# The step of the Vector engine's main loop at which the next band's patches are normalised

A Trainium2 kernel in raw Bass, reviewed for correctness before it was run.

## The reference

~~~python
import numpy as np
import jax
import jax.numpy as jnp
def _softmax(x, axis=-1):
    return jax.nn.softmax(x, axis=axis)
def _gelu(x):
    return jax.nn.gelu(x, approximate=True)
def _silu(x):
    return jax.nn.silu(x)
def _sigmoid(x):
    return jax.nn.sigmoid(x)
def _layernorm(x, axis=-1, eps=1e-05):
    m = jnp.mean(x, axis=axis, keepdims=True)
    v = jnp.var(x, axis=axis, keepdims=True)
    return (x - m) / jnp.sqrt(v + eps)
def _scatter_add(tgt, idx, src, axis=0):
    return tgt.at[idx].add(src)
def _segment_sum(src, seg, n):
    return jax.ops.segment_sum(src, seg, n)
kernel_name = 'mk_conv_preact_d1_conv_nchw128_r2_94fca1'
def setup_inputs(seed: int=0):
    np.random.seed(seed)
    _w = jnp.asarray
    def _rec_inputs():
        import jax
        import jax.numpy as jnp
        _gk = jax.random.key(seed)
        x = -0.000125 + 0.9999 * jax.random.normal(jax.random.fold_in(_gk, 1), (4, 64, 128, 128), jnp.float32)
        return x
    x = _rec_inputs()
    def _L0_conv_setup():
        import jax, jax.numpy as jnp
        import numpy as np
        import math
        B, DIM, H, W = (4, 64, 128, 128)
        HEADS, WS = (4, 8)
        C = DIM // HEADS
        HW = WS * WS
        def _forward(x, w_qkv, b_qkv, w_dw, b_dw, temperature, w_mlp, b_mlp, w_proj, b_proj):
            b, _, h, w = x.shape
            qkv = jnp.einsum('bchw,oc->bohw', x, w_qkv) + b_qkv[None, :, None, None]
            qkv = jax.lax.conv_general_dilated(qkv, w_dw, window_strides=(1, 1), padding=((1, 1), (1, 1)), feature_group_count=3 * DIM, dimension_numbers=('NCHW', 'OIHW', 'NCHW')) + b_dw[None, :, None, None]
            pad_h = (WS - h % WS) % WS
            pad_w = (WS - w % WS) % WS
            qkv = jnp.pad(qkv, ((0, 0), (0, 0), (0, pad_h), (0, pad_w)))
            Hx, Wx = (h + pad_h, w + pad_w)
            h1, w1 = (Hx // WS, Wx // WS)
            qkv = qkv.reshape(b, 3, HEADS, C, h1, WS, w1, WS)
            qkv = qkv.transpose(1, 0, 4, 6, 2, 3, 5, 7).reshape(3, b * h1 * w1, HEADS, C, HW)
            q, k, v = (qkv[0], qkv[1], qkv[2])
            attn = jnp.einsum('nhcx,nhdx->nhcd', q, k) * temperature[None]
            attn = jax.nn.softmax(attn, axis=-1)
            out = jnp.einsum('nhcd,nhdx->nhcx', attn, v)
            gate = jax.nn.gelu(jnp.einsum('nhcx,yx->nhcy', v, w_mlp) + b_mlp, approximate=False)
            out = out * gate
            out = out.reshape(b, h1, w1, HEADS, C, WS, WS)
            out = out.transpose(0, 3, 4, 1, 5, 2, 6).reshape(b, DIM, Hx, Wx)
            out = out[:, :, :h, :w]
            out = jnp.einsum('bchw,oc->bohw', out, w_proj) + b_proj[None, :, None, None]
            return out
        key = jax.random.key(seed)
        ks = jax.random.split(key, 9)
        s = 0.05
        return {'x': jax.random.normal(ks[0], (B, DIM, H, W), jnp.float32), 'w_qkv': jax.random.normal(ks[1], (3 * DIM, DIM), jnp.float32) * s, 'b_qkv': jax.random.normal(ks[2], (3 * DIM,), jnp.float32) * s, 'w_dw': jax.random.normal(ks[3], (3 * DIM, 1, 3, 3), jnp.float32) * s, 'b_dw': jax.random.normal(ks[4], (3 * DIM,), jnp.float32) * s, 'temperature': jnp.ones((HEADS, 1, 1), jnp.float32) / math.sqrt(DIM), 'w_mlp': jax.random.normal(ks[5], (HW, HW), jnp.float32) * s, 'b_mlp': jax.random.normal(ks[6], (HW,), jnp.float32) * s, 'w_proj': jax.random.normal(ks[7], (DIM, DIM), jnp.float32) * s, 'b_proj': jax.random.normal(ks[8], (DIM,), jnp.float32) * s}
    _L0_conv_all = _L0_conv_setup()
    _L0_conv_in = {k: v for k, v in _L0_conv_all.items() if k in ('w_qkv', 'b_qkv', 'w_dw', 'b_dw', 'temperature', 'w_mlp', 'b_mlp', 'w_proj', 'b_proj')}
    del _L0_conv_all
    return {'x': x, 'L0_conv_w_qkv': _L0_conv_in['w_qkv'], 'L0_conv_b_qkv': _L0_conv_in['b_qkv'], 'L0_conv_w_dw': _L0_conv_in['w_dw'], 'L0_conv_b_dw': _L0_conv_in['b_dw'], 'L0_conv_temperature': _L0_conv_in['temperature'], 'L0_conv_w_mlp': _L0_conv_in['w_mlp'], 'L0_conv_b_mlp': _L0_conv_in['b_mlp'], 'L0_conv_w_proj': _L0_conv_in['w_proj'], 'L0_conv_b_proj': _L0_conv_in['b_proj']}
def reference(x, L0_conv_w_qkv, L0_conv_b_qkv, L0_conv_w_dw, L0_conv_b_dw, L0_conv_temperature, L0_conv_w_mlp, L0_conv_b_mlp, L0_conv_w_proj, L0_conv_b_proj):
    import jax
    import jax.numpy as jnp
    def _L0_conv_ref(x, w_qkv, b_qkv, w_dw, b_dw, temperature, w_mlp, b_mlp, w_proj, b_proj):
        import jax, jax.numpy as jnp
        import numpy as np
        import math
        B, DIM, H, W = (4, 64, 128, 128)
        HEADS, WS = (4, 8)
        C = DIM // HEADS
        HW = WS * WS
        def _forward(x, w_qkv, b_qkv, w_dw, b_dw, temperature, w_mlp, b_mlp, w_proj, b_proj):
            b, _, h, w = x.shape
            qkv = jnp.einsum('bchw,oc->bohw', x, w_qkv) + b_qkv[None, :, None, None]
            qkv = jax.lax.conv_general_dilated(qkv, w_dw, window_strides=(1, 1), padding=((1, 1), (1, 1)), feature_group_count=3 * DIM, dimension_numbers=('NCHW', 'OIHW', 'NCHW')) + b_dw[None, :, None, None]
            pad_h = (WS - h % WS) % WS
            pad_w = (WS - w % WS) % WS
            qkv = jnp.pad(qkv, ((0, 0), (0, 0), (0, pad_h), (0, pad_w)))
            Hx, Wx = (h + pad_h, w + pad_w)
            h1, w1 = (Hx // WS, Wx // WS)
            qkv = qkv.reshape(b, 3, HEADS, C, h1, WS, w1, WS)
            qkv = qkv.transpose(1, 0, 4, 6, 2, 3, 5, 7).reshape(3, b * h1 * w1, HEADS, C, HW)
            q, k, v = (qkv[0], qkv[1], qkv[2])
            attn = jnp.einsum('nhcx,nhdx->nhcd', q, k) * temperature[None]
            attn = jax.nn.softmax(attn, axis=-1)
            out = jnp.einsum('nhcd,nhdx->nhcx', attn, v)
            gate = jax.nn.gelu(jnp.einsum('nhcx,yx->nhcy', v, w_mlp) + b_mlp, approximate=False)
            out = out * gate
            out = out.reshape(b, h1, w1, HEADS, C, WS, WS)
            out = out.transpose(0, 3, 4, 1, 5, 2, 6).reshape(b, DIM, Hx, Wx)
            out = out[:, :, :h, :w]
            out = jnp.einsum('bchw,oc->bohw', out, w_proj) + b_proj[None, :, None, None]
            return out
        return _forward(x, w_qkv, b_qkv, w_dw, b_dw, temperature, w_mlp, b_mlp, w_proj, b_proj)
    def _gn(v, G=32, eps=1e-05):
        B_, C_, H_, W_ = v.shape
        g = v.reshape(B_, G, C_ // G, H_, W_)
        m = jnp.mean(g, axis=(2, 3, 4), keepdims=True)
        s = jnp.var(g, axis=(2, 3, 4), keepdims=True)
        return ((g - m) / jnp.sqrt(s + eps)).reshape(v.shape)
    def _ln_c(v, eps=1e-06):
        m = jnp.mean(v, axis=1, keepdims=True)
        s = jnp.var(v, axis=1, keepdims=True)
        return (v - m) / jnp.sqrt(s + eps)
    def _ln_t(v, eps=1e-05):
        m = jnp.mean(v, axis=-1, keepdims=True)
        s = jnp.var(v, axis=-1, keepdims=True)
        return (v - m) / jnp.sqrt(s + eps)
    def _to_tokens(v):
        B_, C_, H_, W_ = v.shape
        return v.reshape(B_, C_, H_ * W_).transpose(0, 2, 1)
    def _from_tokens(t, like):
        B_, C_, H_, W_ = like.shape
        return t.transpose(0, 2, 1).reshape(B_, C_, H_, W_)
    x = x + _L0_conv_ref(_gn(x), L0_conv_w_qkv, L0_conv_b_qkv, L0_conv_w_dw, L0_conv_b_dw, L0_conv_temperature, L0_conv_w_mlp, L0_conv_b_mlp, L0_conv_w_proj, L0_conv_b_proj)
    return x
_drawn_inputs = setup_inputs
def setup_inputs(seed=0):
    import zlib
    import numpy as np
    out = dict(_drawn_inputs(seed))
    spreads = {'L0_conv_temperature': (0.125, 0.6)}
    factors = {'L0_conv_w_qkv': 8.0,
     'L0_conv_b_qkv': 8.0,
     'L0_conv_w_dw': 8.0,
     'L0_conv_b_dw': 8.0,
     'L0_conv_w_mlp': 8.0,
     'L0_conv_b_mlp': 8.0,
     'L0_conv_w_proj': 8.0,
     'L0_conv_b_proj': 64.0}
    for name, (base, spread) in spreads.items():
        noise = np.random.default_rng([zlib.crc32(name.encode()), seed]).standard_normal(out[name].shape)
        drawn = base * np.exp(spread * noise) if base else spread * noise
        out[name] = jnp.asarray(drawn.astype(out[name].dtype))
    for name, factor in factors.items():
        out[name] = (out[name] * factor).astype(out[name].dtype)
    return out
~~~

## The kernel before

This version passed the check below.

~~~python
from contextlib import ExitStack
import numpy as np
import concourse.bass as bass
from concourse import mybir
ALU = mybir.AluOpType
ACT = mybir.ActivationFunctionType
F32 = mybir.dt.float32
AX_X = mybir.AxisListType.X
B, C, H, W = 4, 64, 128, 128
HEADS, WS = 4, 8
HW = WS * WS
QKV = 3 * C
P = 2 * C
PAIRS = B // 2
TAPS = 9
EPS = 1e-5
BAND = 2 * WS
BANDS = H // BAND
CHUNKS = PAIRS * BANDS
COLS = W // WS
HALF = C // 2
NW = 4 * COLS
BATCH = 4
BATCHES = COLS // BATCH
STEPS = CHUNKS * BATCHES
PATCH = WS + 2
NPATCH = PATCH * PATCH
EDGES = 9
K = NPATCH + EDGES
FIXED = 3
WIDE = 2 * BATCH
STAT_ROWS = 512 // W
STATS = H // STAT_ROWS
SPLIT = 16
EDGE_CHUNKS = (1, BANDS - 1, BANDS, BANDS + 1, CHUNKS - 1)
NEG = -3.0e38
TAP_ROWS = 32
PX = 4
def units():
    order = [("build", n) for n in range(HW // PX)] + [("mean", 0), ("var", 0)]
    order += [("mix", 0, g) for g in range(COLS)] + [("dw", 0, v) for v in range(3 * HALF // SPLIT)]
    for i in range(STEPS):
        order += fillers(i)
    return {name: at for at, name in enumerate(order)}
def fillers(i):
    n, a = i // BATCHES + 1, i % BATCHES
    if n == CHUNKS:
        return []
    if a < 2:
        fill = [("mix", n, g) for g in range(8 * a, 8 * a + 8)]
    else:
        fill = [("dw", n, v) for v in range(3 * (a - 2), 3 * (a - 2) + 3)]
    if (n, a) == (BANDS - 1, 1):
        fill += [("mean", 1)]
    if (n, a) == (BANDS - 1, 2):
        fill += [("var", 1)]
    return fill
def build(nc, x, taps, hot, edges, weights, out):
    with ExitStack() as ctx:
        def sb(name, shape, dt=F32):
            return ctx.enter_context(nc.sbuf_tensor(name, shape, dt))
        def psum(name, shape):
            return ctx.enter_context(nc.psum_tensor(name, shape, F32))
        def sem(name):
            return ctx.enter_context(nc.semaphore(name))
        z = sb("z", [P, QKV, NW])
        dw = sb("dw", [P, QKV, HW])
        qkv = sb("qkv", [P, 2, 3, NW, HALF])
        staged = sb("staged", [P, 2, BAND, W])
        T = sb("T", [P, BAND + 2, W + 2])
        patches = sb("patches", [P, 2, COLS, NPATCH])
        seen = sb("seen", [P, 2, BAND // 2, W])
        scores = sb("scores", [P, WIDE, C])
        probs_t = sb("probs_t", [P, WIDE, C])
        v_t = sb("v_t", [P, BATCH * P])
        gate = sb("gate", [P, 2, BATCH, HW])
        mixed = sb("mixed", [P, 2, BATCH, HW])
        neg_max = sb("neg_max", [P, WIDE])
        total = sb("total", [P, WIDE])
        inv_total = sb("inv_total", [P, WIDE])
        stats = sb("stats", [P, STATS, 6])
        mean_var = sb("mean_var", [P, 2])
        small = sb("small", [P, 8])
        zeros = sb("zeros", [P, 2 * (BAND + 2)])
        norm = sb("norm", [P, PAIRS, 2])
        sizes = (P, P, HW, 2 * P, QKV, C, HW, 1)
        consts = sb("consts", [P, sum(sizes)])
        at = [sum(sizes[:n]) for n in range(len(sizes) + 1)]
        ident, group_mean, mlp, proj, w1, other_head, b_mlp, b_proj = (
            consts[:, at[n]:at[n + 1]] for n in range(len(sizes)))
        tap_w = sb("tap_w", [P, 3, QKV])
        hot_b = z[0:TAP_ROWS].rearrange("p c w -> p (c w)")[:, 0:HW * K].rearrange("p (x k) -> p x k", k=K)
        loaded = qkv[:].rearrange("p a k w c -> p (a k w c)").rearrange("p (r w) -> p r w", w=W)
        first = [loaded[:, n * BAND:(n + 1) * BAND] for n in range(6)] + [staged[:, n] for n in range(2)]
        work = [psum("work0", [P, 2, 512]), psum("work1", [P, 2, 512])]
        pair_ps = psum("pair_ps", [P, 2, 512])
        turn_ps, proj_ps = pair_ps[:, 0], pair_ps[:, 1]
        score_ps = psum("score_ps", [P, 2, 512])
        gate_ps = score_ps[:, :, BATCH * C:]
        x_in = [sem(f"x_in{n}") for n in range(BANDS)]
        consts_in = sem("consts_in")
        taps_in = sem("taps_in")
        edges_in = sem("edges_in")
        t_in = sem("t_in")
        seen_in = [sem("seen_in0"), sem("seen_in1")]
        staged_in = [sem("staged_in0"), sem("staged_in1")]
        stored = [sem("stored0"), sem("stored1")]
        zeroed = sem("zeroed")
        taps_ready = sem("taps_ready")
        full = [sem("full0"), sem("full1")]
        free = [sem("free0"), sem("free1")]
        chain = sem("chain")
        first_copied = sem("first_copied")
        aggregated = sem("aggregated")
        centred = sem("centred")
        deviated = sem("deviated")
        seen_done = sem("seen_done")
        patches_ready = sem("patches_ready")
        gate_done = sem("gate_done")
        scores_done = sem("scores_done")
        v_t_done = sem("v_t_done")
        mix_done = sem("mix_done")
        proj_done = sem("proj_done")
        masked = sem("masked")
        max_ready = sem("max_ready")
        shifted = sem("shifted")
        exp_ready = sem("exp_ready")
        total_ready = sem("total_ready")
        inv_ready = sem("inv_ready")
        probs_ready = sem("probs_ready")
        probs_t_ready = sem("probs_t_ready")
        v_t_ready = sem("v_t_ready")
        gate_biased = sem("gate_biased")
        gate_ready = sem("gate_ready")
        table_loaded = sem("table_loaded")
        mixed_ready = sem("mixed_ready")
        out_ready = sem("out_ready")
        number = units()
        halves = x.rearrange("(j b) c h w -> j (b c) h w", j=PAIRS)
        bands = out.rearrange("(j b) c h w -> j (b c) h w", j=PAIRS)
        def wait_full(engine, unit):
            engine.wait_ge(full[number[unit] % 2], number[unit] // 2 + 1)
        def wait_free(engine, unit):
            engine.wait_ge(free[number[unit] % 2], number[unit] // 2 + 1)
        def buffer(unit):
            return number[unit] % 2
        def band_rows(n):
            top = (n % BANDS) * BAND - 1
            return max(top, 0), min(top + BAND + 2, H), max(-top, 0)
        def evacuate_mix(engine, copy, n, g):
            unit = ("mix", n, g)
            wait_full(engine, unit)
            copy(z[0:NPATCH, :, 4 * g:4 * g + 4].rearrange("p c (b t) -> p c b t", t=2),
                 work[buffer(unit)][0:NPATCH, :, 0:2 * QKV].rearrange("p t (b c) -> p c b t", b=2)
                 ).then_inc(free[buffer(unit)], 1)
        def evacuate_dw(engine, copy, n, v):
            unit = ("dw", n, v)
            if n > 1:
                engine.wait_ge(v_t_done, (n - 1) * BATCHES)
            wait_full(engine, unit)
            kind, at = kind_of(v)
            copy(qkv[:, n % 2, kind, :, at:at + SPLIT],
                 work[buffer(unit)][:].rearrange("p a (c w) -> p w (a c)", w=NW)
                 ).then_inc(free[buffer(unit)], 1)
        def kind_of(v):
            return (2, 0, 1)[v // (HALF // SPLIT)], v % (HALF // SPLIT) * SPLIT
        block = ctx.enter_context(nc.Block())
        @block.sync
        def _(sp):
            def load_t(n):
                sp.wait_ge(patches_ready, n)
                lo, hi, to = band_rows(n)
                sp.dma_start(T[:, to:to + hi - lo, 1:1 + W], halves[n // BANDS, :, lo:hi, :]).then_inc(t_in, 16)
            def prefill(n):
                if n < 2:
                    sp.wait_ge(seen_done, 2 * BANDS)
                else:
                    sp.wait_ge(stored[n % 2], (n // 2) * 16)
                rows = slice((n % BANDS) * BAND, (n % BANDS + 1) * BAND)
                sp.dma_start(staged[:, n % 2], halves[n // BANDS, :, rows, :]).then_inc(staged_in[n % 2], 16)
            def load_seen(h):
                if h >= 2:
                    sp.wait_ge(seen_done, 2 * BANDS + h - 1)
                rows = slice(h * (BAND // 2), (h + 1) * (BAND // 2))
                sp.dma_start(seen[:, h % 2], halves[1, :, rows, :]).then_inc(seen_in[h % 2], 16)
            def mark_edges(n):
                wait_full(sp, ("dw", n - 1, 5))
                which = 0 if n % BANDS == 0 else 2 if n % BANDS == BANDS - 1 else 1
                sp.dma_start(z[NPATCH + FIXED:K].rearrange("p c w -> p (c w)"),
                             edges[which, FIXED:]).then_inc(edges_in, 16)
            def store(n):
                sp.wait_ge(out_ready, (n + 1) * BATCHES)
                rows = slice((n % BANDS) * BAND, (n % BANDS + 1) * BAND)
                sp.dma_start(bands[n // BANDS, :, rows, :], staged[:, n % 2]).then_inc(stored[n % 2], 16)
            for n in range(BANDS):
                sp.dma_start(first[n], halves[0, :, n * BAND:(n + 1) * BAND, :]).then_inc(x_in[n], 16)
            prefill(0)
            prefill(1)
            load_t(1)
            load_seen(0)
            load_seen(1)
            for n in range(CHUNKS):
                if n + 1 in EDGE_CHUNKS:
                    mark_edges(n + 1)
                if n < 4:
                    load_seen(4 * n + 2)
                if n:
                    store(n - 1)
                    if n + 1 < CHUNKS:
                        prefill(n + 1)
                if n < 4:
                    load_seen(4 * n + 3)
                if n + 2 < CHUNKS:
                    load_t(n + 2)
                if n < 3:
                    load_seen(4 * n + 4)
                    load_seen(4 * n + 5)
            last = CHUNKS - 1
            for a in range(BATCHES):
                sp.wait_ge(out_ready, last * BATCHES + a + 1)
                columns = slice(a * BATCH * WS, (a + 1) * BATCH * WS)
                sp.dma_start(bands[PAIRS - 1, :, H - BAND:H, columns],
                             staged[:, last % 2, :, columns]).then_inc(stored[last % 2], 16)
            sp.wait_ge(stored[0], 16 * (CHUNKS // 2))
            sp.wait_ge(stored[1], 16 * (CHUNKS // 2 - 1 + BATCHES))
        @block.gpsimd
        def _(pool):
            nc.gpsimd.memset(zeros[:], 0.0).then_inc(zeroed, 1)
        @block.scalar
        def _(act):
            act.dma_start(tap_w[0:TAP_ROWS], taps).then_inc(taps_in, 16)
            act.dma_start(hot_b, hot).then_inc(taps_in, 16)
            act.dma_start(consts[:], weights).then_inc(consts_in, 16)
            act.dma_start(z[NPATCH:K].rearrange("p c w -> p (c w)"), edges[0]).then_inc(edges_in, 16)
            def copy(to, of):
                return nc.scalar.activation(to, of, ACT.Copy)
            def evacuate_build(n):
                unit = ("build", n)
                wait_full(act, unit)
                copy(dw[0:K, :, n * PX:(n + 1) * PX].rearrange("p c (a x) -> p a x c", a=2),
                     work[buffer(unit)][0:K, :, 0:2 * QKV].rearrange("p a (x c) -> p a x c", x=2)
                     ).then_inc(free[buffer(unit)], 1)
            def deviation(pair):
                wait_free(act, ("var", pair))
                nc.scalar.activation(small[:, 3:4], small[:, 2:3], ACT.Sqrt).then_inc(deviated, 1)
            def exponent(i):
                act.wait_ge(shifted, i + 1)
                nc.scalar.activation(scores[:], scores[:], ACT.Exp).then_inc(exp_ready, 1)
            def v_up(i):
                act.wait_ge(v_t_done, i + 1)
                if i:
                    act.wait_ge(mix_done, i)
                nc.scalar.activation(v_t[:], turn_ps, ACT.Copy).then_inc(v_t_ready, 1)
            def gelu(i):
                act.wait_ge(gate_biased, i + 1)
                nc.scalar.activation(gate[:], gate[:], ACT.Gelu).then_inc(gate_ready, 1)
                if i:
                    act.wait_ge(table_loaded, i)
                nc.scalar.activation(small[:, 7:8], zeros[:, 0:1], ACT.Exp).then_inc(table_loaded, 1)
            for n in range(HW // PX):
                evacuate_build(n)
            act.wait_ge(x_in[0], 16)
            act.wait_ge(x_in[1], 16)
            copy(T[:, 1:, 1:1 + W], loaded[:, 0:BAND + 1]).then_inc(first_copied, 1)
            deviation(0)
            act.wait_ge(zeroed, 1)
            for g in range(0, COLS, 2):
                evacuate_mix(act, copy, 0, g)
            for v in range(0, 6, 2):
                evacuate_dw(act, copy, 0, v)
            for i in range(STEPS):
                n, a = i // BATCHES + 1, i % BATCHES
                more = n < CHUNKS
                if more and a < 2:
                    evacuate_mix(act, copy, n, 8 * a)
                    evacuate_mix(act, copy, n, 8 * a + 1)
                if more and a >= 2:
                    evacuate_dw(act, copy, n, 3 * a - 6)
                exponent(i)
                if a >= 2:
                    gelu(i)
                if more and a < 2:
                    evacuate_mix(act, copy, n, 8 * a + 2)
                    evacuate_mix(act, copy, n, 8 * a + 3)
                if more and a >= 2:
                    evacuate_dw(act, copy, n, 3 * a - 5)
                v_up(i)
                if more and a < 2:
                    evacuate_mix(act, copy, n, 8 * a + 4)
                if (n, a) == (BANDS - 1, 3):
                    deviation(1)
                if a < 2:
                    gelu(i)
        @block.vector
        def _(dve):
            links = [0]
            def copy(to, of):
                return nc.vector.tensor_copy(to, of)
            def link(ins):
                links[0] += 1
                ins.then_inc(chain, 1)
                dve.wait_ge(chain, links[0])
            def aggregate(pair):
                dve.wait_ge(seen_done, 2 * BANDS * (pair + 1))
                nc.vector.bn_aggr(mean_var[:], stats[:].rearrange("p n k -> p (n k)")).then_inc(aggregated, 1)
            def centre(pair):
                unit = ("mean", pair)
                wait_full(dve, unit)
                mean = norm[:, pair, 0:1]
                nc.vector.tensor_copy(mean, work[buffer(unit)][:, 0, 0:1]).then_inc(free[buffer(unit)], 1)
                wait_free(dve, unit)
                link(nc.vector.tensor_tensor(small[:, 0:1], mean_var[:, 0:1], mean, ALU.subtract))
                nc.vector.scalar_tensor_tensor(small[:, 1:2], small[:, 0:1], small[:, 0:1], mean_var[:, 1:2],
                                               op0=ALU.mult, op1=ALU.add).then_inc(centred, 1)
            def variance(pair):
                unit = ("var", pair)
                wait_full(dve, unit)
                nc.vector.tensor_scalar(small[:, 2:3], work[buffer(unit)][:, 0, 0:1], EPS, None,
                                        ALU.add).then_inc(free[buffer(unit)], 1)
            def normaliser(pair):
                dve.wait_ge(deviated, pair + 1)
                link(nc.vector.reciprocal(small[:, 4:5], small[:, 3:4]))
                link(nc.vector.scalar_tensor_tensor(small[:, 5:6], small[:, 4:5], small[:, 4:5], small[:, 2:3],
                                                    op0=ALU.mult, op1=ALU.mult))
                link(nc.vector.tensor_scalar(small[:, 5:6], small[:, 5:6], -0.5, 1.5, ALU.mult, ALU.add))
                link(nc.vector.tensor_tensor(norm[:, pair, 1:2], small[:, 4:5], small[:, 5:6], ALU.mult))
            def pad(edge, pair):
                size = edge.shape[1] * edge.shape[2]
                over = zeros[:, 0:size] if size <= 2 * (BAND + 2) else zeros[:, 0:1].to_broadcast([P, size])
                over = over.rearrange("p (r c) -> p r c", r=edge.shape[1])
                link(nc.vector.tensor_scalar(edge, over, norm[:, pair, 0:1], None, ALU.add))
            def normalise(n):
                pair, band = n // BANDS, n % BANDS
                if n:
                    dve.wait_ge(t_in, n * 16)
                else:
                    dve.wait_ge(zeroed, 1)
                    dve.wait_ge(first_copied, 1)
                if band == 0:
                    pad(T[:, :, 0:W + 2:W + 1], pair)
                    pad(T[:, 0:1, :], pair)
                if band == BANDS - 1:
                    pad(T[:, BAND + 1:, :], pair)
                if n:
                    wait_full(dve, ("mix", n - 1, COLS - 1))
                for b in range(2):
                    rows = T[:, b * WS:b * WS + PATCH, :]
                    line = rows.ap[1][0]
                    windows = bass.AP(rows.tensor, rows.offset, [rows.ap[0], [WS, COLS], [line, PATCH], [1, PATCH]])
                    last = nc.vector.tensor_scalar(patches[:, b].rearrange("p w (r c) -> p w r c", r=PATCH), windows,
                                                   norm[:, pair, 0:1], norm[:, pair, 1:2], ALU.subtract, ALU.mult)
                last.then_inc(patches_ready, 1)
            def look(h):
                dve.wait_ge(seen_in[h % 2], (h // 2 + 1) * 16)
                for r in range(2):
                    last = nc.vector.bn_stats(stats[:, 2 * h + r], seen[:, h % 2, 4 * r:4 * r + 4])
                last.then_inc(seen_done, 1)
            def mix(i):
                dve.wait_ge(mix_done, i + 1)
                dve.wait_ge(gate_ready, i + 1)
                if i:
                    dve.wait_ge(proj_done, i)
                nc.vector.tensor_tensor(mixed[:].rearrange("p b g y -> p b (g y)"), pair_ps[:, :, 0:BATCH * HW],
                                        gate[:].rearrange("p b g y -> p b (g y)"), ALU.mult).then_inc(mixed_ready, 1)
            def scores_up(i):
                dve.wait_ge(scores_done, i + 1)
                if i:
                    dve.wait_ge(probs_t_ready, i)
                over = [P, 2, BATCH, C]
                nc.vector.tensor_tensor(scores[:].rearrange("p (h g) d -> p h g d", h=2),
                                        score_ps[:, :, 0:BATCH * C].rearrange("p h (g d) -> p h g d", d=C),
                                        other_head.unsqueeze(1).unsqueeze(1).to_broadcast(over),
                                        ALU.add).then_inc(masked, 1)
                dve.wait_ge(masked, i + 1)
                nc.vector.tensor_reduce(neg_max[:], scores[:], AX_X, ALU.max, negate=True).then_inc(max_ready, 1)
                dve.wait_ge(max_ready, i + 1)
                nc.vector.tensor_tensor(scores[:], scores[:], neg_max[:].unsqueeze(2).to_broadcast([P, WIDE, C]),
                                        ALU.add).then_inc(shifted, 1)
            def gate_up(i):
                dve.wait_ge(gate_done, i + 1)
                if i:
                    dve.wait_ge(mixed_ready, i)
                nc.vector.tensor_tensor(
                    gate[:], gate_ps.rearrange("p b (g y) -> p b g y", y=HW),
                    b_mlp.unsqueeze(1).unsqueeze(1).to_broadcast([P, 2, BATCH, HW]), ALU.add).then_inc(gate_biased, 1)
            def divide(i):
                dve.wait_ge(exp_ready, i + 1)
                nc.vector.tensor_reduce(total[:], scores[:], AX_X, ALU.add).then_inc(total_ready, 1)
                dve.wait_ge(total_ready, i + 1)
                nc.vector.reciprocal(inv_total[:], total[:]).then_inc(inv_ready, 1)
                dve.wait_ge(inv_ready, i + 1)
                nc.vector.tensor_tensor(scores[:], scores[:], inv_total[:].unsqueeze(2).to_broadcast([P, WIDE, C]),
                                        ALU.mult).then_inc(probs_ready, 1)
            def turn(i):
                dve.wait_ge(probs_ready, i + 1)
                if i:
                    dve.wait_ge(mix_done, i)
                nc.vector.transpose(probs_t[:].rearrange("p w d -> p (w d)"),
                                    scores[:].rearrange("p w d -> p (w d)")).then_inc(probs_t_ready, 1)
            def residual(i):
                n, a = i // BATCHES, i % BATCHES
                dve.wait_ge(proj_done, i + 1)
                dve.wait_ge(staged_in[n % 2], (n // 2 + 1) * 16)
                to = staged[:, n % 2, :, a * BATCH * WS:(a + 1) * BATCH * WS]
                nc.vector.scalar_tensor_tensor(to, proj_ps.rearrange("p (r c) -> p r c", r=BAND),
                                               b_proj, to, op0=ALU.add, op1=ALU.add).then_inc(out_ready, 1)
            dve.wait_ge(taps_in, 16 * 2)
            wide = tap_w[0:TAP_ROWS]
            nc.vector.tensor_tensor(wide[:, 0], wide[:, 0], wide[:, 1], ALU.mult).then_inc(taps_ready, 1)
            dve.wait_ge(taps_ready, 1)
            nc.vector.tensor_tensor(wide[:, 0], wide[:, 0], wide[:, 2], ALU.mult).then_inc(taps_ready, 1)
            for n in range(BANDS):
                dve.wait_ge(x_in[n], 16)
                for r in range(BAND // STAT_ROWS):
                    last = nc.vector.bn_stats(stats[:, n * (BAND // STAT_ROWS) + r],
                                              first[n][:, r * STAT_ROWS:(r + 1) * STAT_ROWS])
                last.then_inc(seen_done, 2)
            dve.wait_ge(consts_in, 16)
            aggregate(0)
            centre(0)
            variance(0)
            normaliser(0)
            normalise(0)
            for g in range(1, COLS, 2):
                evacuate_mix(dve, copy, 0, g)
            normalise(1)
            for v in range(1, 6, 2):
                evacuate_dw(dve, copy, 0, v)
            for i in range(STEPS):
                n, a = i // BATCHES + 1, i % BATCHES
                if i:
                    mix(i - 1)
                if (n, a) == (BANDS - 1, 2):
                    centre(1)
                if (n, a) == (BANDS - 1, 3):
                    variance(1)
                scores_up(i)
                gate_up(i)
                divide(i)
                turn(i)
                if i:
                    residual(i - 1)
                if n < CHUNKS and a >= 2:
                    evacuate_dw(dve, copy, n, 3 * a - 4)
                if i < 2 * BANDS:
                    look(i)
                if i == 2 * BANDS:
                    aggregate(1)
                if (n, a) == (BANDS - 1, 3):
                    normaliser(1)
                if a == 3 and n + 1 < CHUNKS:
                    normalise(n + 1)
                if n < CHUNKS and a < 2:
                    for g in range(8 * a + 5, 8 * a + 8):
                        evacuate_mix(dve, copy, n, g)
            mix(STEPS - 1)
            residual(STEPS - 1)
        @block.tensor
        def _(pe):
            def take(unit):
                if number[unit] > 1:
                    pe.wait_ge(free[buffer(unit)], number[unit] // 2)
                return work[buffer(unit)]
            def build_dw(n):
                unit = ("build", n)
                to = take(unit)
                for m in range(PX):
                    last = nc.tensor.matmul(to[0:K, m // 2, m % 2 * QKV:(m % 2 + 1) * QKV], hot_b[:, n * PX + m, :],
                                            tap_w[0:TAP_ROWS, 0], start=True, stop=True)
                last.then_inc(full[buffer(unit)], 1)
            def group_mean_of(pair):
                unit = ("mean", pair)
                to = take(unit)
                pe.wait_ge(aggregated, pair + 1)
                nc.tensor.matmul(to[:, 0, 0:1], group_mean, mean_var[:, 0:1], start=True,
                                 stop=True).then_inc(full[buffer(unit)], 1)
            def group_var_of(pair):
                unit = ("var", pair)
                to = take(unit)
                pe.wait_ge(centred, pair + 1)
                nc.tensor.matmul(to[:, 0, 0:1], group_mean, small[:, 1:2], start=True,
                                 stop=True).then_inc(full[buffer(unit)], 1)
            def mix_channels(n, g):
                unit = ("mix", n, g)
                to = take(unit)
                if g == 0:
                    pe.wait_ge(patches_ready, n + 1)
                for b in range(2):
                    for t in range(2):
                        image = slice(t * C, (t + 1) * C)
                        last = nc.tensor.matmul(
                            to[0:NPATCH, t, b * QKV:(b + 1) * QKV],
                            patches[image, b, g], w1[image],
                            start=True, stop=True)
                last.then_inc(full[buffer(unit)], 1)
            def depthwise(n, v):
                unit = ("dw", n, v)
                to = take(unit)
                if v == 0:
                    wait_free(pe, ("build", HW // PX - 2))
                    wait_free(pe, ("build", HW // PX - 1))
                    wait_free(pe, ("mix", n, COLS - 2))
                    wait_free(pe, ("mix", n, COLS - 1))
                    pe.wait_ge(edges_in, 16 * (1 + sum(n >= m for m in EDGE_CHUNKS)))
                kind, at = kind_of(v)
                for m in range(SPLIT):
                    for h in range(2):
                        c = kind * C + h * HALF + at + m
                        last = nc.tensor.matmul(to[h * HW:(h + 1) * HW, m // 8, m % 8 * NW:(m % 8 + 1) * NW],
                                                dw[0:K, c, :], z[0:K, c, :], start=True, stop=True)
                last.then_inc(full[buffer(unit)], 1)
            def fill(units):
                for unit in units:
                    if unit[0] == "mix":
                        mix_channels(*unit[1:])
                    elif unit[0] == "dw":
                        depthwise(*unit[1:])
                    elif unit[0] == "mean":
                        group_mean_of(unit[1])
                    else:
                        group_var_of(unit[1])
            def qkv_of(n):
                wait_free(pe, ("dw", n, 4))
                wait_free(pe, ("dw", n, 5))
            def windows(i, g):
                at = 4 * (i % BATCHES * BATCH + g)
                return qkv[:, i // BATCHES % 2, :, at:at + 4].rearrange("p k w c -> p k (w c)")
            def side(b, h):
                return slice((h ^ b) * HW, (h ^ b) * HW + HW)
            def score(i):
                if i:
                    pe.wait_ge(masked, i)
                    pe.wait_ge(gate_biased, i)
                for g in range(BATCH):
                    q, k = windows(i, g)[:, 0], windows(i, g)[:, 1]
                    for b in range(2):
                        pair = slice(b * C, (b + 1) * C)
                        for h in range(2):
                            rows = slice(h * HW, (h + 1) * HW)
                            last = nc.tensor.matmul(score_ps[pair, h, g * C:(g + 1) * C], q[rows, pair], k[rows, pair],
                                                    start=True, stop=True)
                last.then_inc(scores_done, 1)
            def gates(i):
                pe.wait_ge(masked, i + 1)
                for g in range(BATCH):
                    for b in range(2):
                        for h in range(2):
                            rows = slice(h * HW, (h + 1) * HW)
                            last = nc.tensor.matmul(gate_ps[side(b, h), b, g * HW:(g + 1) * HW],
                                                    windows(i, g)[rows, 2, b * C:(b + 1) * C], mlp[rows],
                                                    start=True, stop=True)
                last.then_inc(gate_done, 1)
            def turn_v(i):
                if i:
                    pe.wait_ge(mixed_ready, i)
                for g in range(BATCH):
                    last = nc.tensor.transpose(pair_ps[:, 0, g * P:(g + 1) * P], windows(i, g)[:, 2], ident)
                last.then_inc(v_t_done, 1)
            def apply_probs(i):
                pe.wait_ge(v_t_ready, i + 1)
                pe.wait_ge(probs_t_ready, i + 1)
                if i:
                    pe.wait_ge(out_ready, i)
                for g in range(BATCH):
                    for h in range(2):
                        at = slice((2 * g + h) * HW, (2 * g + h + 1) * HW)
                        for b in range(2):
                            rows = slice(b * C, (b + 1) * C)
                            last = nc.tensor.matmul(pair_ps[side(b, h), b, g * HW:(g + 1) * HW],
                                                    probs_t[rows, h * BATCH + g, :], v_t[rows, at],
                                                    start=True, stop=True)
                last.then_inc(mix_done, 1)
            def project(i):
                pe.wait_ge(mixed_ready, i + 1)
                for b in range(2):
                    last = nc.tensor.matmul(proj_ps[:, b * 4 * HW:(b + 1) * 4 * HW], proj[:, b * P:(b + 1) * P],
                                            mixed[:, b].rearrange("p g (r c) -> p r g c", c=WS),
                                            start=True, stop=True)
                last.then_inc(proj_done, 1)
            pe.wait_ge(taps_in, 16 * 2)
            pe.wait_ge(taps_ready, 2)
            for n in range(HW // PX):
                build_dw(n)
            pe.wait_ge(consts_in, 16)
            group_mean_of(0)
            group_var_of(0)
            for g in range(COLS):
                mix_channels(0, g)
            for v in range(6):
                depthwise(0, v)
            for i in range(STEPS):
                units_now = fillers(i)
                cut = (2, 4, 6) if i % BATCHES < 2 else (1, 2, 3)
                if i % BATCHES == 0:
                    qkv_of(i // BATCHES)
                score(i)
                fill(units_now[:cut[0]])
                gates(i)
                fill(units_now[cut[0]:cut[1]])
                if i:
                    project(i - 1)
                turn_v(i)
                fill(units_now[cut[1]:cut[2]])
                apply_probs(i)
                fill(units_now[cut[2]:])
            project(STEPS - 1)
_ORDER = ("x", "taps", "hot", "edges", "weights")
def _hot():
    hot = np.zeros((TAP_ROWS, HW, K), np.float32)
    for y in range(WS):
        for x in range(WS):
            at = hot[:, y * WS + x]
            for tap in range(TAPS):
                dy, dx = divmod(tap, 3)
                at[tap, (y + dy) * PATCH + x + dx] = 1
                left, right = x == 0 and dx == 0, x == WS - 1 and dx == 2
                top, bottom = y == 0 and dy == 0, y == WS - 1 and dy == 2
                at[TAPS + tap, NPATCH:] = (1, -left, -right, -top, -bottom, top and left, top and right,
                                           bottom and left, bottom and right)
            at[2 * TAPS, NPATCH] = 1
    return hot.reshape(TAP_ROWS, HW * K)
def _edges():
    w = np.arange(NW)
    g, b = w // 4, w // 2 % 2
    rows = []
    for at in range(3):
        left, right = g == 0, g == COLS - 1
        top, bottom = (b == 0) & (at == 0), (b == 1) & (at == 2)
        rows.append(np.stack([w >= 0, left, right, top, bottom, top & left, top & right, bottom & left,
                              bottom & right]))
    return np.repeat(np.stack(rows)[:, :, None].astype(np.float32), QKV, 2).reshape(3, EDGES, QKV * NW)
def _other_head():
    head = np.arange(P) % C // (C // HEADS)
    return np.where(head[:, None] == head[None, :C], 0.0, NEG).astype(np.float32)
def kernel(x, L0_conv_w_qkv, L0_conv_b_qkv, L0_conv_w_dw, L0_conv_b_dw, L0_conv_temperature, L0_conv_w_mlp,
           L0_conv_b_mlp, L0_conv_w_proj, L0_conv_b_proj):
    import concourse.bacc as _bacc
    from concourse.bass_utils import run_bass_kernel_spmd as _run
    def everywhere(row):
        return np.broadcast_to(row, (P, row.size))
    w_qkv, w_dw = np.asarray(L0_conv_w_qkv), np.asarray(L0_conv_w_dw).reshape(QKV, TAPS)
    b_qkv, b_dw = np.asarray(L0_conv_b_qkv), np.asarray(L0_conv_b_dw)
    f = w_qkv.dtype
    none = np.zeros((TAP_ROWS - 2 * TAPS - 1, QKV), f)
    ones = np.ones((TAPS, QKV), f)
    per_head = np.repeat(np.asarray(L0_conv_temperature).reshape(HEADS), C // HEADS)
    temper = np.concatenate([per_head, np.ones(2 * C, f)])
    chan = np.arange(P)
    group = (0.5 * (chan[:, None] // 2 == chan[None, :] // 2)).astype(f)
    w_proj = np.asarray(L0_conv_w_proj)
    proj = np.zeros((2, 2, HALF, 2, 2, C), f)
    for b in range(2):
        for h in range(2):
            for t in range(2):
                proj[h ^ b, t, :, b, t] = w_proj[:, h * HALF:(h + 1) * HALF].T
    arrays = {
        "x": np.asarray(x),
        "taps": np.concatenate([
            np.concatenate([w_dw.T, w_dw.T, b_dw[None], none]),
            np.concatenate([ones, np.broadcast_to(b_qkv, (TAPS, QKV)), ones[:1], none]),
            np.broadcast_to(temper, (TAP_ROWS, QKV))], 1),
        "hot": _hot(),
        "edges": _edges(),
        "weights": np.concatenate([
            np.eye(P, dtype=f), group, np.concatenate([np.asarray(L0_conv_w_mlp).T] * 2),
            proj.reshape(P, 2 * P), np.concatenate([w_qkv.T] * 2), _other_head(),
            everywhere(np.asarray(L0_conv_b_mlp)), np.concatenate([np.asarray(L0_conv_b_proj)] * 2).reshape(P, 1)], 1),
    }
    nc = _bacc.Bacc("TRN2", target_bir_lowering=False, num_devices=1)
    given, args = {}, []
    for name in _ORDER:
        a = np.ascontiguousarray(arrays[name])
        given[f"in_{name}"] = a
        args.append(nc.dram_tensor(f"in_{name}", a.shape, mybir.dt.from_np(a.dtype), kind="ExternalInput").ap())
    args.append(nc.dram_tensor("out_y", (B, C, H, W), F32, kind="ExternalOutput").ap())
    build(nc, *args)
    return _run(nc, [given], core_ids=[0]).results[0]["out_y"]
~~~

## The change

The Vector engine prepares the patches of a later band while the current band's attention steps run. The change runs `normalise(n + 1)` one step earlier in each group of four, at `a == 2`. The mixing matmuls of chunk `n` have finished with `patches` by then. The patches are therefore ready well before the Tensor engine's `mix_channels(n + 1, 0)` needs them, and the last step of the group is left lighter.

~~~diff
--- before.py
+++ after.py
@@ -447,9 +447,9 @@
                 if i == 2 * BANDS:
                     aggregate(1)
                 if (n, a) == (BANDS - 1, 3):
                     normaliser(1)
-                if a == 3 and n + 1 < CHUNKS:
+                if a == 2 and n + 1 < CHUNKS:
                     normalise(n + 1)
                 if n < CHUNKS and a < 2:
                     for g in range(8 * a + 5, 8 * a + 8):
                         evacuate_mix(dve, copy, n, g)
~~~

## The check

The check is the build for the chip, then a run in the instruction-level simulator with its race detector on. The run must end, and the outputs must be finite and agree with the reference within bounds. The ways it can end:

A. it passes
B. a data race: two accesses to the same memory (SBUF, PSUM or DRAM) that nothing orders, a PSUM bank conflict among them
C. a semaphore race: a wait that different increments can meet, or an increment or clear that is not ordered with a wait and can change what the wait sees
D. deadlock or hang: instructions wait on each other for ever, whether the build finds the cycle, the simulator stops, or the run times out
E. NaN or inf turns up in an output or on the way
F. wrong values: finite, but they differ from the reference by more than the check allows
G. a read of memory that was never written or still holds another tile's data, or an access out of bounds
H. the build refuses the kernel: no space, an operand or instruction that the hardware rules do not allow, or a check of the builder such as low-precision accumulation
I. the chip stops the program with an error

## The review, before the run

The move touches `T`, `patches`, `norm`, `zeros`, and the semaphores `t_in`, `patches_ready`, `full` and `chain`. BATCHES is 4, CHUNKS is 16 and STEPS is 64. `normalise(n + 1)` now runs at i = 4(n-1)+2 instead of 4(n-1)+3.

**`patches` overwritten while in use.** The Tensor engine reads `patches` in `mix_channels(n, g)`, which `fillers` places at a = 0 and a = 1. `normalise(n + 1)` keeps `wait_full(dve, ("mix", n - 1, COLS - 1))`, which names `("mix", n, 15)` here. The Vector engine has itself evacuated that unit at the end of a = 1. Safe.

**`T` and `t_in`.** `load_t(m)` waits for `patches_ready >= m`, so only one load of `T` is in flight, and `normalise(m)` waits for `t_in >= 16*m`. Safe.

**Deadlock through the sync queue.** In its iteration m the queue issues `load_t(m+2)`, which the Vector engine now needs at step 4m+2.
- `store(m-1)` comes first and needs `out_ready >= 4m`, met by `residual(4m-1)` at step 4m.
- `load_seen(4m+3)` also comes first and needs `seen_done >= 16+4m+2`, met by `look(4m+1)` at step 4m+1.
- `mark_edges(m+1)` needs `("dw", m, 5)`, which comes from the previous group.

All of these precede step 4m+2. There is one step of slack less, but no cycle.

**Semaphore totals.** `normalise` is still called once per chunk: 0 and 1 before the loop, 2 to 15 inside it. `patches_ready` therefore reaches 16 in the same order. `mix_channels(n, 0)` waits for n+1 as before.

**Pads.** For chunk 8, `pad` uses `norm[:, 1, 0:1]`. `centre(1)` writes it at `(n, a) == (BANDS - 1, 2)`, earlier in the same step, and `wait_free(dve, unit)` orders it. Safe.

**`norm[:, 1, 1:2]`, the second pair's inverse deviation.** This place deserves the least trust. Chunk 8 is the first chunk of pair 1 (`pair, band = n // BANDS, n % BANDS`). Its call comes from n = 7, so it moves from i = 27 to i = 26.

The statistics chain did not move:
- i = 25: the Tensor engine runs `("mean", 1)`.
- i = 26: the Vector engine runs `centre(1)`, and the Tensor engine runs `("var", 1)` afterwards.
- i = 27: the Vector engine runs `variance(1)`, the Scalar engine runs `deviation(1)`, and the Vector engine runs `normaliser(1)`.

Only the last `link` of `normaliser(1)` writes `norm[:, pair, 1:2]` for pair 1. In the old order `normaliser(1)` stood directly above `normalise(8)` in the same step. Now `normalise(8)` runs a full step earlier, and its `tensor_scalar` takes `norm[:, pair, 0:1], norm[:, pair, 1:2], ALU.subtract, ALU.mult`.

No semaphore wait covers that scalar now: the wait on its write is the one in `link`, which stands behind the write on the Vector engine, and the read has moved above both. Nothing writes column 1 of pair 1 before this: `normaliser(0)` writes pair 0 only, and no memset touches `norm`. `norm` is a dedicated `sbuf_tensor`, so it does not alias earlier data.

The simulator's unwritten SBUF is NaN, so all of chunk 8's `patches` become (T - mean) * NaN. They pass through `mix`, `z`, the depthwise matmuls, the softmax and the projection into batches 2 and 3, rows 0 to 15. Later chunks of pair 1 read the proper scale, because `normaliser(1)` has run by then.

**Race detector on `norm`.** The early read and the write at i = 27 are both on the Vector engine, in queue order with waits between them. No race report is expected.

**Build rules.** Shapes, dtypes, partitions and banks are unchanged.

The root is a read of never-written SBUF. It shows itself as NaN, so the doubt is only whether the tool names the read or the NaN.

Chances: A 2%, B 2%, C 1%, D 2%, E 55%, F 3%, G 34%, H 0.5%, I 0.5%.

Forecast: E.

## The result

The version read memory that it had not written, or went out of bounds.

~~~text
RuntimeError: Attempt to read data for sbuf tensor norm (id: 25) accessed memory that's uninitialized
~~~

## The repair

A later version passed the same check. Against the failing version:

~~~diff
--- before.py
+++ after.py
@@ -50,9 +50,9 @@
         fill = [("mix", n, g) for g in range(8 * a, 8 * a + 8)]
     else:
         fill = [("dw", n, v) for v in range(3 * (a - 2), 3 * (a - 2) + 3)]
+    if (n, a) == (BANDS - 1, 0):
+        fill += [("mean", 1)]
     if (n, a) == (BANDS - 1, 1):
-        fill += [("mean", 1)]
-    if (n, a) == (BANDS - 1, 2):
         fill += [("var", 1)]
     return fill
 def build(nc, x, taps, hot, edges, weights, out):
@@ -287,7 +287,7 @@
                 v_up(i)
                 if more and a < 2:
                     evacuate_mix(act, copy, n, 8 * a + 4)
-                if (n, a) == (BANDS - 1, 3):
+                if (n, a) == (BANDS - 1, 2):
                     deviation(1)
                 if a < 2:
                     gelu(i)
@@ -430,9 +430,9 @@
                 n, a = i // BATCHES + 1, i % BATCHES
                 if i:
                     mix(i - 1)
+                if (n, a) == (BANDS - 1, 1):
+                    centre(1)
                 if (n, a) == (BANDS - 1, 2):
-                    centre(1)
-                if (n, a) == (BANDS - 1, 3):
                     variance(1)
                 scores_up(i)
                 gate_up(i)
@@ -446,7 +446,7 @@
                     look(i)
                 if i == 2 * BANDS:
                     aggregate(1)
-                if (n, a) == (BANDS - 1, 3):
+                if (n, a) == (BANDS - 1, 2):
                     normaliser(1)
                 if a == 2 and n + 1 < CHUNKS:
                     normalise(n + 1)
~~~

## Which parts matter

Each of these was run through the same check:

- only the part of the repair at lines 53 to 55 (from `if (n, a) == (BANDS - 1, 1):`) of the failing version: deadlocked ("DeadlockException: Deadlock detected! / simulate(): machine quiescent with 44 timeline(s) still parked — deadlock: /   core 0 I-12131: parked on SemWait { wait: SyncWait { sync_type: semaphore, id: 96, ant_name: Some("barrier_Pool_Activation_PE_DVE_SP_gather"), wait_mode: sem_ge_imm, wait_value: Some(4), wait_reg: None }, receive_overhead_ns: 8 }")
- only the part of the repair at lines 433 to 435 (from `if (n, a) == (BANDS - 1, 2):`) of the failing version: deadlocked ("DeadlockException: Deadlock detected! / simulate(): machine quiescent with 46 timeline(s) still parked — deadlock: /   core 0 I-12131: parked on SemWait { wait: SyncWait { sync_type: semaphore, id: 96, ant_name: Some("barrier_Pool_Activation_PE_DVE_SP_gather"), wait_mode: sem_ge_imm, wait_value: Some(4), wait_reg: None }, receive_overhead_ns: 8 }")
- only the part of the repair at lines 449 to 449 (from `if (n, a) == (BANDS - 1, 3):`) of the failing version: deadlocked ("DeadlockException: Deadlock detected! / simulate(): machine quiescent with 49 timeline(s) still parked — deadlock: /   core 0 I-12131: parked on SemWait { wait: SyncWait { sync_type: semaphore, id: 96, ant_name: Some("barrier_Pool_Activation_PE_DVE_SP_gather"), wait_mode: sem_ge_imm, wait_value: Some(4), wait_reg: None }, receive_overhead_ns: 8 }")
- the repair without its part at lines 53 to 55 (from `if (n, a) == (BANDS - 1, 1):`) of the failing version: deadlocked ("DeadlockException: Deadlock detected! / simulate(): machine quiescent with 46 timeline(s) still parked — deadlock: /   core 0 I-12131: parked on SemWait { wait: SyncWait { sync_type: semaphore, id: 96, ant_name: Some("barrier_Pool_Activation_PE_DVE_SP_gather"), wait_mode: sem_ge_imm, wait_value: Some(4), wait_reg: None }, receive_overhead_ns: 8 }")
- the repair without its part at lines 290 to 290 (from `if (n, a) == (BANDS - 1, 3):`) of the failing version: deadlocked ("DeadlockException: Deadlock detected! / simulate(): machine quiescent with 49 timeline(s) still parked — deadlock: /   core 0 I-12131: parked on SemWait { wait: SyncWait { sync_type: semaphore, id: 96, ant_name: Some("barrier_Pool_Activation_PE_DVE_SP_gather"), wait_mode: sem_ge_imm, wait_value: Some(4), wait_reg: None }, receive_overhead_ns: 8 }")
- the repair without its part at lines 433 to 435 (from `if (n, a) == (BANDS - 1, 2):`) of the failing version: deadlocked ("DeadlockException: Deadlock detected! / simulate(): machine quiescent with 44 timeline(s) still parked — deadlock: /   core 0 I-12131: parked on SemWait { wait: SyncWait { sync_type: semaphore, id: 96, ant_name: Some("barrier_Pool_Activation_PE_DVE_SP_gather"), wait_mode: sem_ge_imm, wait_value: Some(4), wait_reg: None }, receive_overhead_ns: 8 }")

## Why

The fault is the new order of two lines on the Vector engine. The change sets `if a == 2 and n + 1 < CHUNKS:` above `normalise(n + 1)`, while `if (n, a) == (BANDS - 1, 3):` above `normaliser(1)` stays.

BANDS is 128 // 16 = 8 and `n` is `i // BATCHES + 1`, so n = 7 covers i = 24 to 27. `normalise(8)` moves from i = 27 to i = 26. In it `pair, band = n // BANDS, n % BANDS` gives pair 1, band 0.

The pads read `norm[:, 1, 0:1]`, which `centre(1)` wrote earlier in the same step. The window `tensor_scalar` also reads `norm[:, 1, 1:2]`. Its only writer is the last `link` of `normaliser(1)`, at i = 27; `normaliser(0)` writes pair 0 only. The message names only `norm`. Column and step follow from the code.

The repair moves the whole chain one step earlier:

- i = 24, Tensor engine: `("mean", 1)`
- i = 25, Vector engine: `centre(1)`
- i = 25, Tensor engine: `("var", 1)`
- i = 26: `variance(1)`, `deviation(1)` and `normaliser(1)`, the last directly above `normalise(8)`

The scale is then written before it is read, so this cures the fault. The line that removes the bad read is the `normaliser(1)` condition. The other moves let it run there without a hang. The runs of parts agree; the places of the hangs below come from the code.

- **Only `normaliser(1)` moved, or all but `deviation(1)`: deadlocked.** At i = 26 the Vector engine stands at `dve.wait_ge(deviated, pair + 1)`. The Scalar engine reaches `deviation(1)` in its step 27, after `exponent(27)`. That needs `shifted` from `scores_up(27)`, which lies behind the parked Vector engine.
- **Only `centre`/`variance` moved, or all but the fillers: deadlocked.** At i = 25 `centre(1)` waits for `("mean", 1)`, which comes after `apply_probs(25)` on the Tensor engine. Before that, `gates(25)` waits for `masked` from `scores_up(25)`, which follows `centre(1)`.
- **Only the fillers moved, or all but `centre`/`variance`: deadlocked.** The mean unit takes a work buffer at the end of step 24. In step 25, `("mix", 7, 9)` is two units later, so it needs that buffer and waits for `free`. `centre(1)` frees it at i = 26. The Vector engine is held before that, in `gate_up(25)`, by `gate_done`; `gates(25)` stands after `("mix", 7, 9)`.

Each pair of runs reports the same number of parked timelines (49, 46 and 44), which fits a shared place but does not prove it.

So no line of the repair is shown to be idle: the runs show the need for the fillers, the `deviation(1)` line and the `centre`/`variance` lines. Leaving out only the `normaliser(1)` line was not run; by the code it brings back the first message. The `deviation(1)` line alone was not run either.

The smallest cure is to put `a == 3` back: that is the earlier version, which passed.

## On a chip

It would do harm on a chip too: by the code, all of chunk 8's `patches` are scaled by whatever bytes lie in `norm[:, 1, 1:2]`, since the write comes a step later. That makes the first band of batches 2 and 3 wrong unless those bytes happen to hold the right value; what SBUF holds at that point is shown nowhere.

## The review in hindsight

The review named the cause and the place: `normalise(8)` at i = 26 reads `norm[:, 1, 1:2]` before `normaliser(1)` at i = 27. The step that decided it was listing every write of that column and counting the trips of writer and reader.

It forecast E where the result is G. The step that went wrong is "The simulator's unwritten SBUF is NaN, so all of chunk 8's `patches` become (T - mean) * NaN". It assumed that the read goes through and NaN travels on. The tool stopped at the read itself, with "accessed memory that's uninitialized". Having called the root "a read of never-written SBUF", the review should have put the read before its consequence; in this run the check stopped at the read. No line of the kernel settles that. The course of the NaN through the softmax and the projection was never seen, because the run ended first.

## What to carry to other kernels

When a call moves earlier in an unrolled pipeline, list every operand it reads, small per-partition scalars included. Find each one's last writer and count the trip of both. Here the only wait on the write of the scale is the one in `link`, which stands behind the write on the same engine; a reader moved above it is held back by nothing.

If the producer moves too, move its whole chain across the engines: here three incomplete subsets tried alone, and three more that each left out one part, all deadlocked.
